# A change to a kernel

A Trainium2 kernel in Tile for eight cores. Each change is traced through the code before it is run; then its result is given, and at the end why.

## The inputs

From the reference program:

~~~python
kernel_name = 'mk_recurrent_d1_jaxref_r8_4da4af'
~~~

The reference program's inputs, by name, type and shape, before any split over the cores:

~~~text
L0_attn_x: bfloat16 [8, 512, 128]
L0_attn_Wkqv: bfloat16 [4, 128, 384]
L0_attn_Wm1: bfloat16 [4, 128, 256]
L0_attn_bm1: bfloat16 [4, 256]
L0_attn_Wm2: bfloat16 [4, 128, 128]
L0_attn_bm2: bfloat16 [4, 128]
L0_attn_gn_g: bfloat16 [4, 128]
L0_attn_gn_b: bfloat16 [4, 128]
L0_attn_Wf1: bfloat16 [4, 128, 256]
L0_attn_bf1: bfloat16 [4, 256]
L0_attn_Wf2: bfloat16 [4, 256, 128]
L0_attn_bf2: bfloat16 [4, 128]
L0_attn_ln_g: bfloat16 [4, 128]
L0_attn_ln_b: bfloat16 [4, 128]
L0_ffn_gate_w: bfloat16 [128, 8]
L0_ffn_w1: bfloat16 [8, 128, 512]
L0_ffn_b1: bfloat16 [8, 512]
L0_ffn_w2: bfloat16 [8, 512, 128]
L0_ffn_b2: bfloat16 [8, 128]
~~~

## The kernel

This version passes the check below.

~~~python
import numpy as np
import ml_dtypes
import concourse.bass as bass
import concourse.tile as tile
from concourse import mybir
from concourse.kernels.custom_comms.mesh import tile_mesh_allgather_device
from contextlib import ExitStack
BF = mybir.dt.bfloat16
FH = mybir.dt.float16
F32 = mybir.dt.float32
AF = mybir.ActivationFunctionType
OP = mybir.AluOpType
AX = mybir.AxisListType
L, S, D, NT, E = 4, 512, 128, 4, 8
ZS = 1.0 / 256.0
PS = 1.0 / 256.0
LATER = -20000
def input_shard_spec():
    return {"L0_attn_x": (("core_a", "core_b", "hbm"), None, None)}
def kernel(tc: tile.TileContext, ins: dict, outs: list) -> None:
    nc = tc.nc
    out = outs[0]
    V, A, P, T = nc.vector, nc.scalar, nc.gpsimd, nc.tensor
    eye = np.eye(128, dtype=np.float32)
    one = np.ones((128, 128), np.float32)
    cb_np = np.concatenate([eye, one, one / 65536.0, one / 128.0], 1).astype(ml_dtypes.bfloat16)
    epc = np.full((128, 1), np.sqrt(128 * 1e-5), np.float32)
    ch_np = np.concatenate([eye, np.triu(one) * ZS, eye - 1.0 / 128.0, np.ones((128, 256)), epc, np.zeros((128, 1))], 1).astype(np.float16)
    tok = np.arange(512, dtype=np.float32).reshape(4, 128).T
    rn_np = (1.0 + np.sqrt(tok)) * np.sqrt(128.0) * ZS
    desc_np = np.tile(np.arange(8, 0, -1, dtype=np.float32)[None, :], (128, 4))
    cf_np = np.concatenate([rn_np, np.full((128, 4), -0.5), np.full((128, 4), 1e-5), desc_np], 1).astype(np.float32)
    cb_d = nc.inline_tensor(cb_np, name="cb_d")
    ch_d = nc.inline_tensor(ch_np, name="ch_d")
    cf_d = nc.inline_tensor(cf_np, name="cf_d")
    EPSM = float(1e-5 * PS * PS)
    with ExitStack() as es:
        cp = es.enter_context(tc.sbuf_pool(name="const", bufs=1))
        wk = es.enter_context(tc.sbuf_pool(name="work", bufs=2))
        sm = es.enter_context(tc.sbuf_pool(name="small", bufs=4))
        dr = es.enter_context(tc.tile_pool(name="dr", bufs=1, space=bass.MemoryType.DRAM))
        ps = es.enter_context(tc.psum_pool(name="ps", bufs=6))
        pm = es.enter_context(tc.psum_pool(name="pm", bufs=2))
        def pst(shape, dt=F32, name="c"):
            return ps.tile(shape, dt, tag="c", name=name)
        def pmt(shape, dt=F32, name="m"):
            return pm.tile(shape, dt, tag="m", name=name)
        X = cp.tile([128, 4, 128], BF, name="X")
        nc.sync.dma_start(out=X[:], in_=ins["L0_attn_x"][0].rearrange("(t p) d -> p t d", p=128))
        cf = cp.tile([128, cf_np.shape[1]], F32, name="cf")
        nc.sync.dma_start(out=cf[:], in_=cf_d[:])
        ch = cp.tile([128, ch_np.shape[1]], FH, name="ch")
        nc.sync.dma_start(out=ch[:], in_=ch_d[:])
        cb = cp.tile([128, 512], BF, name="cb")
        nc.sync.dma_start(out=cb[:], in_=cb_d[:])
        wkqv = cp.tile([128, L, 384], BF, name="wkqv")
        nc.sync.dma_start(out=wkqv[:], in_=ins["L0_attn_Wkqv"].rearrange("l d f -> d l f"))
        wm1 = cp.tile([128, L, 256], BF, name="wm1")
        nc.sync.dma_start(out=wm1[:], in_=ins["L0_attn_Wm1"].rearrange("l d f -> d l f"))
        R = cp.tile([128, 128], BF, name="R")
        rows, r0 = {}, 0
        for nm in ["L0_attn_gn_g", "L0_attn_gn_b", "L0_attn_bf2", "L0_attn_ln_g", "L0_attn_ln_b", "L0_attn_bm2"]:
            P.dma_start(out=R[r0 : r0 + 4, :], in_=ins[nm][:, :])
            rows[nm] = r0
            r0 += 4
        NR = r0
        bm1r = cp.tile([1, L, 256], BF, name="bm1r")
        P.dma_start(out=bm1r[:], in_=ins["L0_attn_bm1"][:, :].unsqueeze(0))
        bm2r = cp.tile([1, L, 128], BF, name="bm2r")
        nc.sync.dma_start(out=bm2r[:], in_=ins["L0_attn_bm2"][:, :].unsqueeze(0))
        bf1r = cp.tile([1, L, 256], BF, name="bf1r")
        nc.sync.dma_start(out=bf1r[:], in_=ins["L0_attn_bf1"][:, :].unsqueeze(0))
        gw = cp.tile([128, 8], BF, name="gw")
        nc.sync.dma_start(out=gw[:], in_=ins["L0_ffn_gate_w"][:, :])
        wm2 = cp.tile([128, L, 128], BF, name="wm2")
        nc.sync.dma_start(out=wm2[:], in_=ins["L0_attn_Wm2"].rearrange("l d f -> d l f"))
        wf1 = cp.tile([128, L, 256], BF, name="wf1")
        nc.sync.dma_start(out=wf1[:], in_=ins["L0_attn_Wf1"].rearrange("l d f -> d l f"))
        wf2 = cp.tile([128, L, 2, 128], BF, name="wf2")
        nc.sync.dma_start(out=wf2[:], in_=ins["L0_attn_Wf2"].rearrange("l (h p) d -> p l h d", p=128))
        lgB = cp.tile([128, L, 128], BF, name="lgB")
        nc.sync.dma_start(out=lgB[:], in_=ins["L0_attn_ln_g"][:, :].partition_broadcast(128))
        lbB = cp.tile([128, L, 128], BF, name="lbB")
        nc.sync.dma_start(out=lbB[:], in_=ins["L0_attn_ln_b"][:, :].partition_broadcast(128))
        w1 = cp.tile([128, E, 128, 4], BF, name="w1")
        nc.sync.dma_start(out=w1[:].rearrange("p e f c -> p e (f c)"), in_=ins["L0_ffn_w1"].rearrange("e d f -> d e f"))
        w2 = cp.tile([128, E, 4, 128], BF, name="w2")
        nc.sync.dma_start(out=w2[:].rearrange("p e c d -> p e (c d)"), in_=ins["L0_ffn_w2"].rearrange("e (p c) d -> p e (c d)", p=128))
        b1r = cp.tile([8, 128, 4], BF, name="b1r")
        nc.sync.dma_start(out=b1r[:].rearrange("e f c -> e (f c)"), in_=ins["L0_ffn_b1"][:, :])
        b2r = cp.tile([8, 128], BF, name="b2r")
        nc.sync.dma_start(out=b2r[:], in_=ins["L0_ffn_b2"][:, :])
        identb, onesb, invN, inv128 = (cb[:, i * 128 : (i + 1) * 128] for i in range(4))
        ident, upper, cent = (ch[:, i * 128 : (i + 1) * 128] for i in range(3))
        ones1 = ch[0:1, 384:640]
        epsc = ch[0:1, 640:641]
        rn, nhalf, epst = cf[:, 0:4], cf[:, 4:8], cf[:, 8:12]
        desc = cf[:, 12:44].rearrange("p (t e) -> p t e", e=8)
        def rsqrt(dst, src, n):
            P.tensor_tensor(out=dst, in0=src, in1=nhalf[:, 0:n], op=OP.pow)
        mv0 = cp.tile([128, 4, 2], F32, name="mv0")
        for t in range(4):
            st = sm.tile([128, 6], F32, name="st0")
            V.bn_stats(out=st[:], in_=X[:, t, :])
            V.bn_aggr(out=mv0[:, t, :], in_=st[:])
        ve0 = sm.tile([128, 4], F32, name="ve0")
        V.tensor_tensor(out=ve0[:], in0=mv0[:, :, 1], in1=epst, op=OP.add)
        rstd0 = cp.tile([128, 4], F32, name="rstd0")
        rsqrt(rstd0[:], ve0[:], 4)
        def new_h():
            h = wk.tile([128, 4, 132], FH, name="htok")
            P.memset(h[:, :, 128:129], 1.0)
            return h
        htok = new_h()
        xnT = cp.tile([128, 512], FH, name="xnT")
        for hf in range(2):
            tp = pst([128, 2, 128], FH, "tp")
            for k in range(2):
                t = 2 * hf + k
                V.tensor_scalar(out=htok[:, t, 0:128], in0=X[:, t, :], scalar1=mv0[:, t, 0:1], scalar2=rstd0[:, t : t + 1], op0=OP.subtract, op1=OP.mult)
                T.transpose(tp[:, k, :], htok[:, t, 0:128], ident)
            A.activation(out=xnT[:, hf * 256 : hf * 256 + 256], in_=tp[:].rearrange("p t d -> p (t d)"), func=AF.Copy)
        pt_ps = pmt([128, 64], BF, "pt_ps")
        T.transpose(pt_ps[:, 0:NR], R[0:NR, :], identb[0:NR, 0:NR])
        PT = cp.tile([128, 32], F32, name="PT")
        V.tensor_copy(out=PT[:, 0:NR], in_=pt_ps[:, 0:NR])
        def par(nm, i):
            return PT[:, rows[nm] + i : rows[nm] + i + 1]
        AT, W1f, W2h, Wbar, Wf2c, bfr, gbb, b2c = [], [], [], [], [], [], [], []
        def prep_a(l):
            tpw = pmt([128, 3, 128], BF, "tpw")
            for i in range(3):
                T.transpose(tpw[:, i, :], wkqv[:, l, i * 128 : (i + 1) * 128], identb)
            wT = wk.tile([128, 3, 128], BF, name="wT")
            A.activation(out=wT[:], in_=tpw[:], func=AF.Copy)
            fold = pmt([128, 384], F32, "fold")
            T.matmul(fold[:, 0:128], lhsT=wT[:, 1, :], rhs=wT[:, 0, :], start=True, stop=True)
            T.matmul(fold[:, 128:384], lhsT=wT[:, 2, :], rhs=wm1[:, l, :], start=True, stop=True)
            fw = cp.tile([128, 384], FH, name=f"fw{l}")
            A.activation(out=fw[:], in_=fold[:], func=AF.Copy)
            AT.append(fw[:, 0:128])
            W1f.append(fw[:, 128:384])
        def prep_b(l):
            h2 = cp.tile([128, 128], BF, name=f"w2h{l}")
            ws = sm.tile([128, 1], F32, name="ws")
            V.tensor_scalar(out=h2[:], in0=wm2[:, l, :], scalar1=0.5, scalar2=0.0, op0=OP.mult, op1=OP.add, accum_out=ws[:])
            W2h.append(h2)
            wb = cp.tile([128, 128], BF, name=f"wb{l}")
            V.tensor_scalar(out=wb[:], in0=invN, scalar1=ws[:], scalar2=None, op0=OP.mult)
            Wbar.append(wb)
            rs = sm.tile([128, 2], F32, name="rs")
            V.tensor_reduce(out=rs[:], in_=wf2[:, l, :, :], axis=AX.X, op=OP.add)
            V.tensor_scalar(out=rs[:], in0=rs[:], scalar1=1.0 / 128, scalar2=None, op0=OP.mult)
            wc = cp.tile([128, 2, 128], FH, name=f"wf2c{l}")
            for h in range(2):
                V.tensor_scalar(out=wc[:, h, :], in0=wf2[:, l, h, :], scalar1=rs[:, h : h + 1], scalar2=None, op0=OP.subtract)
            Wf2c.append(wc)
            cc = cp.tile([128, 2], BF, name=f"b2c{l}")
            V.tensor_copy(out=cc[:, 0:1], in_=par("L0_attn_bf2", l))
            V.tensor_scalar(out=cc[:, 1:2], in0=par("L0_attn_bm2", l), scalar1=PS, scalar2=None, op0=OP.mult)
            b2c.append(cc)
            bp = pmt([1, 256], F32, "bp")
            T.matmul(bp[:], lhsT=cc[:, 0:1], rhs=wf1[:, l, :], start=True, stop=True)
            br = cp.tile([1, 256], FH, name=f"bfr{l}")
            V.tensor_tensor(out=br[:], in0=bf1r[:, l, :], in1=bp[:], op=OP.subtract)
            bfr.append(br)
            g = cp.tile([128, 1], F32, name=f"gbb{l}")
            V.tensor_tensor(out=g[:], in0=par("L0_attn_gn_b", l), in1=par("L0_attn_bf2", l), op=OP.add)
            gbb.append(g)
        b2s = cp.tile([1, L, 128], BF, name="b2s")
        V.tensor_scalar(out=b2s[:], in0=bm2r[:], scalar1=PS, scalar2=None, op0=OP.mult)
        prep_a(0)
        prep_b(0)
        fin = {}
        def evac(eng, dst, src):
            if eng is A:
                A.activation(out=dst, in_=src, func=AF.Copy)
            else:
                V.tensor_copy(out=dst, in_=src)
        def layer(l, hT, htok):
            last = l == L - 1
            HS = [slice(0, 256), slice(256, 512)]
            qT = wk.tile([128, 512], FH, name="qT")
            for hf in range(2):
                qp = pst([128, 256], F32, "qp")
                T.matmul(qp[:], lhsT=AT[l], rhs=hT[:, HS[hf]], start=True, stop=True)
                evac(A if hf == 0 else V, qT[:, HS[hf]], qp[:])
            Hp = pst([128, 3, 129], F32, "Hp")
            Hs = wk.tile([128, 3, 132], FH, name="Hs")
            for c in range(3):
                for t in range(c + 1):
                    T.matmul(Hp[:, c, :], lhsT=htok[:, t, 0:128], rhs=htok[:, t, 0:129], start=(t == 0), stop=(t == c))
            A.activation(out=Hs[:, :, 0:129], in_=Hp[:], func=AF.Copy, scale=ZS)
            hb = wk.tile([128, 512], FH, name="hb")
            for hf in range(2):
                V.tensor_scalar(out=hb[:, HS[hf]], in0=hT[:, HS[hf]], scalar1=gbb[l][:], scalar2=None, op0=OP.add)
            sT = wk.tile([128, 4, 128], FH, name="sT")
            for hf in range(2):
                sp = pst([128, 2, 128], F32, "sp")
                for k in range(2):
                    t = 2 * hf + k
                    sl = slice(t * 128, (t + 1) * 128)
                    T.matmul(sp[:, k, :], lhsT=hT[:, sl], rhs=qT[:, sl], start=True, stop=True)
                V.tensor_tensor(out=sT[:, 2 * hf : 2 * hf + 2, :], in0=sp[:], in1=upper.unsqueeze(1).to_broadcast([128, 2, 128]), op=OP.mult)
            zs = wk.tile([128, 4, 128], FH, name="zs")
            rT = wk.tile([128, 512], FH, name="rT")
            for hf in range(2):
                tq = pst([128, 2], F32, "tq")
                zp = pst([128, 2, 128], F32, "zp")
                for dst, c0, c1 in ((tq, 128, 129), (zp, 0, 128)):
                    for k in range(2):
                        t = 2 * hf + k
                        sl = slice(t * 128, (t + 1) * 128)
                        o = dst[:, k, :] if dst is zp else dst[:, k : k + 1]
                        if t:
                            T.matmul(o, lhsT=qT[:, sl], rhs=Hs[:, t - 1, c0:c1], start=True, stop=False)
                        T.matmul(o, lhsT=sT[:, t, :], rhs=htok[:, t, c0:c1], start=(t == 0), stop=True)
                c1_ = sm.tile([128, 2], F32, name="c1")
                V.tensor_tensor(out=c1_[:], in0=tq[:], in1=rn[:, 2 * hf : 2 * hf + 2], op=OP.max)
                cc = sm.tile([128, 2], F32, name="cc")
                V.scalar_tensor_tensor(out=cc[:], in0=tq[:], scalar=-1.0, in1=c1_[:], op0=OP.mult, op1=OP.max)
                rc = sm.tile([128, 2], F32, name="rc")
                V.reciprocal(out=rc[:], in_=cc[:])
                evac(A, zs[:, 2 * hf : 2 * hf + 2, :], zp[:])
                rp = pst([128, 2, 128], F32, "rp")
                for k in range(2):
                    t = 2 * hf + k
                    dg = wk.tile([128, 128], FH, name="dg", bufs=4)
                    V.tensor_scalar(out=dg[:], in0=ident, scalar1=rc[:, k : k + 1], scalar2=None, op0=OP.mult)
                    T.matmul(rp[:, k, :], lhsT=zs[:, t, :], rhs=dg[:], start=True, stop=True)
                evac(A if hf == 0 else V, rT[:, HS[hf]], rp[:].rearrange("p k i -> p (k i)"))
            pp = wk.tile([128, 512], FH, name="pp")
            pacc = sm.tile([128, 2], F32, name="pacc")
            pab = sm.tile([128, 2], BF, name="pab")
            ea = sm.tile([128, 2], F32, name="ea")
            eab = sm.tile([128, 2], BF, name="eab")
            mps = []
            mm = pst([128, 2], F32, "mm")
            for hf in range(2):
                ap_ = pst([128, 256], F32, "ap_")
                gp = pst([128, 256], F32, "gp")
                g2 = pst([128, 256], F32, "g2")
                for dst, h in ((ap_, 0), (gp, 1), (g2, 1)):
                    T.matmul(dst[:], lhsT=bm1r[:, l, h * 128 : h * 128 + 128], rhs=ones1, start=True, stop=False)
                for dst, h in ((ap_, 0), (gp, 1), (g2, 1)):
                    T.matmul(dst[:], lhsT=W1f[l][:, h * 128 : h * 128 + 128], rhs=rT[:, HS[hf]], start=False, stop=True)
                ab = wk.tile([128, 256], FH, name="ab")
                A.activation(out=ab[:], in_=ap_[:], func=AF.Copy, scale=PS)
                th = wk.tile([128, 256], FH, name="th")
                A.activation(out=th[:], in_=gp[:], func=AF.Tanh, scale=0.5)
                w = wk.tile([128, 256], FH, name="w")
                V.tensor_tensor(out=w[:], in0=g2[:], in1=ab[:], op=OP.mult)
                V.scalar_tensor_tensor(out=pp[:, HS[hf]], in0=th[:], scalar=1.0, in1=w[:], op0=OP.add, op1=OP.mult, accum_out=pacc[:, hf : hf + 1])
            for hf in range(2):
                mp = pst([128, 256], F32, "mp")
                T.matmul(mp[:], lhsT=b2s[:, l, :], rhs=ones1, start=True, stop=False)
                T.matmul(mp[:], lhsT=W2h[l][:], rhs=pp[:, HS[hf]], start=False, stop=True)
                mps.append(mp)
                sq = wk.tile([128, 256], BF, name="sq")
                A.activation(out=sq[:], in_=mp[:], func=AF.Square, accum_out=ea[:, hf : hf + 1])
            V.tensor_copy(out=pab[:], in_=pacc[:])
            T.matmul(mm[:, 0:1], lhsT=inv128, rhs=b2c[l][:, 1:2], start=True, stop=False)
            for hf in range(2):
                T.matmul(mm[:, 0:1], lhsT=Wbar[l][:], rhs=pab[:, hf : hf + 1], start=False, stop=(hf == 1))
            ms = sm.tile([128, 2], F32, name="ms")
            V.tensor_copy(out=ms[:, 0:1], in_=mm[:, 0:1])
            V.tensor_scalar(out=ms[:, 1:2], in0=ms[:, 0:1], scalar1=ms[:, 0:1], scalar2=EPSM, op0=OP.mult, op1=OP.subtract)
            V.tensor_copy(out=eab[:], in_=ea[:])
            m2 = pst([128, 1], F32, "m2")
            for hf in range(2):
                T.matmul(m2[:], lhsT=invN, rhs=eab[:, hf : hf + 1], start=(hf == 0), stop=(hf == 1))
            vv = sm.tile([128, 1], F32, name="vv")
            V.tensor_scalar(out=vv[:], in0=m2[:], scalar1=ms[:, 1:2], scalar2=None, op0=OP.subtract)
            rr = sm.tile([128, 1], F32, name="rr")
            rsqrt(rr[:], vv[:], 1)
            y = wk.tile([128, 512], FH, name="y")
            us = []
            for hf in range(2):
                u = wk.tile([128, 256], F32, name="u")
                V.tensor_scalar(out=u[:], in0=mps[hf][:], scalar1=ms[:, 0:1], scalar2=par("L0_attn_gn_g", l), op0=OP.subtract, op1=OP.mult)
                us.append(u)
            gl = [wk.tile([128, 512], FH, name=f"gl{h}") for h in range(2)]
            for hf in range(2):
                V.scalar_tensor_tensor(out=y[:, HS[hf]], in0=us[hf][:], scalar=rr[:], in1=hb[:, HS[hf]], op0=OP.mult, op1=OP.add)
            for hf in range(2):
                for h in range(2):
                    fp = pst([128, 256], F32, "fp")
                    T.matmul(fp[:], lhsT=bfr[l][:, h * 128 : (h + 1) * 128], rhs=ones1, start=True, stop=False)
                    T.matmul(fp[:], lhsT=wf1[:, l, h * 128 : (h + 1) * 128], rhs=y[:, HS[hf]], start=False, stop=True)
                    A.activation(out=gl[h][:, HS[hf]], in_=fp[:], func=AF.Gelu)
            nh = new_h() if not last else None
            hTn = wk.tile([128, 512], FH, name="hT") if not last else None
            dps = []
            for hf in range(2):
                dp = pst([128, 2, 129], F32, "dp")
                for k in range(2):
                    t = 2 * hf + k
                    sl = slice(t * 128, (t + 1) * 128)
                    if hf == 1:
                        T.matmul(dp[:, k, 128:129], lhsT=ones1[:, 0:128], rhs=epsc, start=True, stop=True)
                    T.matmul(dp[:, k, 0:128], lhsT=y[:, sl], rhs=cent, start=True, stop=False)
                    T.matmul(dp[:, k, 0:128], lhsT=gl[0][:, sl], rhs=Wf2c[l][:, 0, :], start=False, stop=False)
                    T.matmul(dp[:, k, 0:128], lhsT=gl[1][:, sl], rhs=Wf2c[l][:, 1, :], start=False, stop=True)
                dps.append(dp)
            for hf in range(2):
                dp = dps[hf]
                ve = sm.tile([128, 2], F32, name="ve")
                if hf == 0:
                    m4 = sm.tile([128, 2, 2], F32, name="m4")
                    for k in range(2):
                        s6 = sm.tile([128, 6], F32, name="s6")
                        V.bn_stats(out=s6[:], in_=dp[:, k, 0:128])
                        V.bn_aggr(out=m4[:, k, :], in_=s6[:])
                    V.tensor_scalar(out=ve[:], in0=m4[:, :, 1], scalar1=1e-5, scalar2=None, op0=OP.add)
                else:
                    for k in range(2):
                        sq = wk.tile([128, 129], BF, name="sq2")
                        A.activation(out=sq[:], in_=dp[:, k, :], func=AF.Square, scale=float(1.0 / np.sqrt(128.0)), accum_out=ve[:, k : k + 1])
                rs = sm.tile([128, 2], F32, name="rsd")
                rsqrt(rs[:], ve[:], 2)
                hs2 = slice(2 * hf, 2 * hf + 2)
                if not last:
                    xg = wk.tile([128, 2, 128], FH, name="xg")
                    V.tensor_tensor(out=xg[:], in0=dp[:, :, 0:128], in1=rs[:].unsqueeze(2).to_broadcast([128, 2, 128]), op=OP.mult)
                    tp = pst([128, 2, 128], FH, "tp")
                    for k in range(2):
                        T.transpose(tp[:, k, :], xg[:, k, :], ident)
                    tf = tp[:].rearrange("p t d -> p (t d)")
                    lg, lb = par("L0_attn_ln_g", l), par("L0_attn_ln_b", l)
                    if hf == 0:
                        A.activation(out=hTn[:, HS[hf]], in_=tf, func=AF.Identity, bias=lb, scale=lg)
                    else:
                        V.tensor_scalar(out=hTn[:, HS[hf]], in0=tf, scalar1=lg, scalar2=lb, op0=OP.mult, op1=OP.add)
                    xq = wk.tile([128, 2, 128], FH, name="xq")
                    V.tensor_tensor(out=xq[:], in0=xg[:], in1=lgB[:, l, :].unsqueeze(1).to_broadcast([128, 2, 128]), op=OP.mult)
                    P.tensor_tensor(out=nh[:, hs2, 0:128], in0=xq[:], in1=lbB[:, l, :].unsqueeze(1).to_broadcast([128, 2, 128]), op=OP.add)
                else:
                    xo = wk.tile([128, 2, 128], F32, name="xo")
                    for k in range(2):
                        V.scalar_tensor_tensor(out=xo[:, k, :], in0=dp[:, k, 0:128], scalar=rs[:, k : k + 1], in1=fin["G1"][:, 2 * hf + k, :], op0=OP.mult, op1=OP.mult)
                    V.tensor_tensor(out=fin["mine"][:, hs2, :], in0=xo[:], in1=fin["X1"][:, hs2, :], op=OP.add)
            return hTn, nh
        def moe():
            xp = pmt([128, 4, 128], BF, "xp")
            for t in range(4):
                T.transpose(xp[:, t, :], X[:, t, :], identb)
            xT = cp.tile([128, 512], BF, name="xT")
            A.activation(out=xT[:], in_=xp[:].rearrange("p t d -> p (t d)"), func=AF.Copy)
            lp = pmt([128, 5, 8], F32, "lp")
            for t in range(4):
                T.matmul(lp[:, t, :], lhsT=xT[:, t * 128 : (t + 1) * 128], rhs=gw[:], start=True, stop=True)
            T.matmul(lp[:, 4, :], lhsT=onesb, rhs=gw[:], start=True, stop=True)
            gsum = sm.tile([128, 8], F32, name="gsum")
            V.tensor_copy(out=gsum[:], in_=lp[:, 4, :])
            nm = sm.tile([128, 4], F32, name="nm")
            V.tensor_scalar(out=nm[:], in0=mv0[:, :, 0], scalar1=-1.0, scalar2=None, op0=OP.mult)
            lg = cp.tile([128, 4, 8], F32, name="lg")
            for t in range(4):
                V.scalar_tensor_tensor(out=lg[:, t, :], in0=gsum[:], scalar=nm[:, t : t + 1], in1=lp[:, t, :], op0=OP.mult, op1=OP.add)
            lm = sm.tile([128, 4], F32, name="lm")
            V.tensor_reduce(out=lm[:], in_=lg[:], axis=AX.X, op=OP.max)
            dd = cp.tile([128, 4, 8], F32, name="dd")
            V.tensor_tensor(out=dd[:], in0=lg[:], in1=lm[:].unsqueeze(2).to_broadcast([128, 4, 8]), op=OP.subtract)
            m8 = cp.tile([128, 4, 8], F32, name="m8")
            V.scalar_tensor_tensor(out=m8[:], in0=dd[:], scalar=0.0, in1=desc, op0=OP.is_ge, op1=OP.mult)
            fm = sm.tile([128, 4], F32, name="fm")
            V.tensor_reduce(out=fm[:], in_=m8[:], axis=AX.X, op=OP.max)
            sel = cp.tile([128, 4, 8], F32, name="sel")
            V.tensor_tensor(out=sel[:], in0=m8[:], in1=fm[:].unsqueeze(2).to_broadcast([128, 4, 8]), op=OP.is_equal)
            selb = cp.tile([128, 8, 4], BF, name="selb")
            V.tensor_copy(out=selb[:].rearrange("p e t -> p t e"), in_=sel[:])
            sp_ = pmt([32, 128], BF, "sp_")
            T.transpose(sp_[:], selb[:].rearrange("p e t -> p (e t)"), identb)
            sT32 = cp.tile([32, 128], BF, name="sT32")
            V.tensor_copy(out=sT32[:], in_=sp_[:])
            sd = dr.tile([8, 512], BF, name="sd")
            nc.sync.dma_start(out=sd[:, :].rearrange("e (t p) -> (e t) p", p=128), in_=sT32[:])
            selB = cp.tile([128, 8, 512], BF, name="selB")
            nc.sync.dma_start(out=selB[:], in_=sd[:, :].partition_broadcast(128))
            sel8 = cp.tile([8, 512], BF, name="sel8")
            nc.sync.dma_start(out=sel8[:], in_=sd[:, :])
            V.tensor_tensor(out=dd[:], in0=dd[:], in1=rstd0[:].unsqueeze(2).to_broadcast([128, 4, 8]), op=OP.mult)
            te = cp.tile([128, 4, 8], F32, name="te")
            A.activation(out=te[:], in_=dd[:], func=AF.Tanh, scale=0.5)
            dn = cp.tile([128, 4, 8], F32, name="dn")
            V.tensor_scalar(out=dn[:], in0=te[:], scalar1=-1.0, scalar2=1.0, op0=OP.mult, op1=OP.add)
            V.reciprocal(out=dn[:], in_=dn[:])
            V.scalar_tensor_tensor(out=dn[:], in0=te[:], scalar=1.0, in1=dn[:], op0=OP.add, op1=OP.mult)
            cw = cp.tile([128, 4], F32, name="cw")
            V.tensor_reduce(out=cw[:], in_=dn[:], axis=AX.X, op=OP.add)
            V.reciprocal(out=cw[:], in_=cw[:])
            hcw = cp.tile([128, 4], F32, name="hcw")
            V.tensor_scalar(out=hcw[:], in0=cw[:], scalar1=0.5, scalar2=None, op0=OP.mult)
            xm = cp.tile([128, 8, 512], FH, name="xm")
            for e in range(E):
                V.tensor_tensor(out=xm[:, e, :], in0=xnT[:], in1=selB[:, e, :], op=OP.mult)
            hm = cp.tile([128, 4, 512], FH, name="hm")
            for c in range(4):
                for hf in range(2):
                    hp = pmt([128, 256], F32, "hp")
                    sl = slice(hf * 256, hf * 256 + 256)
                    T.matmul(hp[:], lhsT=b1r[:, :, c], rhs=sel8[:, sl], start=True, stop=False)
                    for e in range(E):
                        T.matmul(hp[:], lhsT=w1[:, e, :, c], rhs=xm[:, e, sl], start=False, stop=(e == E - 1))
                    A.activation(out=hm[:, c, sl], in_=hp[:], func=AF.Gelu)
            yacc = cp.tile([128, 4, 128], F32, name="yacc")
            for e in range(E):
                for hf in range(2):
                    yp = pmt([128, 2, 128], F32, "yp")
                    ts = slice(2 * hf, 2 * hf + 2)
                    for k in range(2):
                        t = 2 * hf + k
                        for c in range(4):
                            T.matmul(yp[:, k, :], lhsT=hm[:, c, t * 128 : (t + 1) * 128], rhs=w2[:, e, c, :], start=(c == 0), stop=(c == 3))
                    if e == 0:
                        V.tensor_copy(out=yacc[:, ts, :], in_=yp[:])
                    else:
                        V.copy_predicated(yacc[:, ts, :], sel[:, ts, e].unsqueeze(2).to_broadcast([128, 2, 128]).bitcast(mybir.dt.uint32), yp[:])
            ff = cp.tile([128, 4, 128], F32, name="ff")
            gg = cp.tile([128, 4, 128], F32, name="gg")
            G1 = cp.tile([128, 4, 128], F32, name="G1")
            X1 = cp.tile([128, 4, 128], F32, name="X1")
            for t in range(4):
                bp2 = pmt([128, 128], F32, "bp2")
                T.matmul(bp2[:], lhsT=sel8[:, t * 128 : (t + 1) * 128], rhs=b2r[:], start=True, stop=True)
                V.tensor_tensor(out=ff[:, t, :], in0=yacc[:, t, :], in1=bp2[:], op=OP.add)
                tg = wk.tile([128, 128], F32, name="tg")
                A.activation(out=tg[:], in_=ff[:, t, :], func=AF.Tanh, scale=hcw[:, t : t + 1])
                V.tensor_scalar(out=ff[:, t, :], in0=ff[:, t, :], scalar1=hcw[:, t : t + 1], scalar2=None, op0=OP.mult)
                V.scalar_tensor_tensor(out=gg[:, t, :], in0=tg[:], scalar=1.0, in1=ff[:, t, :], op0=OP.add, op1=OP.mult)
                P.tensor_tensor(out=G1[:, t, :], in0=gg[:, t, :], in1=lgB[:, L - 1, :], op=OP.mult)
                P.tensor_tensor(out=X1[:, t, :], in0=gg[:, t, :], in1=lbB[:, L - 1, :], op=OP.mult)
                P.tensor_tensor(out=X1[:, t, :], in0=X1[:, t, :], in1=X[:, t, :], op=OP.add)
            fin.update(G1=G1, X1=X1)
        fin["mine"] = cp.tile([128, 4, 128], BF, name="mine")
        hT, htok = layer(0, xnT, htok)
        with tc.high_priority(offset=LATER):
            for l in range(1, L):
                prep_a(l)
                prep_b(l)
            moe()
        for l in range(1, L):
            hT, htok = layer(l, hT, htok)
        mine = fin["mine"]
        every = cp.tile([128, 8, 512], BF, name="every")
        tile_mesh_allgather_device(tc, every[:], mine[:].rearrange("p t d -> p (t d)"), "R p f -> S p R f", replica_groups=[list(range(8))])
        nc.sync.dma_start(out=out[:, :, :].rearrange("r (t p) d -> p r t d", p=128), in_=every[:].rearrange("p r (t d) -> p r t d", d=128))
~~~

## The check

Each version is built for the chip and then run in the instruction-level simulator with its race detector on. The run must end, and the outputs must be finite and agree with the reference within bounds. A version can fail by a data race, a semaphore race, a deadlock, NaN or inf, wrong values, a read of memory that it has not written, or a refusal by the build. The simulator fills memory that was never written with NaN and refuses most reads of bytes that still belong to an earlier tile. Tile gives a tile its slot at its first write; tiles of one tag take their slots in the order in which the code first writes them, while other ready work may be reordered; a deadlock over slots is found when the kernel is built. The race detector takes semaphore waits and drains, with what follows from them, as order. Queue order serves between TensorE's matmuls and transposes, except in the row-tile case below; on another engine it does not order a compute instruction's write after an earlier compute instruction's read, whatever the distance. It also counts as data races, when nothing orders them, two engines on one PSUM bank and 32-partition quadrant, reads included; two matmuls from different row tiles of one tiling mode into one bank and quadrant; and two Pool instructions in which different Q7 cores both read or both write the same 16 partitions, the cores being counted from each operand's start partition. A wait on an engine's compute instruction covers its earlier compute instructions. Most reads of SBUF or PSUM bytes last written under another tensor's name are refused, padding included.

## Change 1, to the kernel above

~~~diff
--- before.py
+++ after.py
@@ -3,7 +3,6 @@
 import concourse.bass as bass
 import concourse.tile as tile
 from concourse import mybir
-from concourse.kernels.custom_comms.mesh import tile_mesh_allgather_device
 from contextlib import ExitStack
 BF = mybir.dt.bfloat16
 FH = mybir.dt.float16
@@ -23,16 +22,20 @@
     V, A, P, T = nc.vector, nc.scalar, nc.gpsimd, nc.tensor
     eye = np.eye(128, dtype=np.float32)
     one = np.ones((128, 128), np.float32)
-    cb_np = np.concatenate([eye, one, one / 65536.0, one / 128.0], 1).astype(ml_dtypes.bfloat16)
-    epc = np.full((128, 1), np.sqrt(128 * 1e-5), np.float32)
-    ch_np = np.concatenate([eye, np.triu(one) * ZS, eye - 1.0 / 128.0, np.ones((128, 256)), epc, np.zeros((128, 1))], 1).astype(np.float16)
     tok = np.arange(512, dtype=np.float32).reshape(4, 128).T
     rn_np = (1.0 + np.sqrt(tok)) * np.sqrt(128.0) * ZS
     desc_np = np.tile(np.arange(8, 0, -1, dtype=np.float32)[None, :], (128, 4))
     cf_np = np.concatenate([rn_np, np.full((128, 4), -0.5), np.full((128, 4), 1e-5), desc_np], 1).astype(np.float32)
-    cb_d = nc.inline_tensor(cb_np, name="cb_d")
-    ch_d = nc.inline_tensor(ch_np, name="ch_d")
-    cf_d = nc.inline_tensor(cf_np, name="cf_d")
+    blob = np.concatenate(
+        [
+            eye.astype(ml_dtypes.bfloat16).view(np.uint16),
+            eye.astype(np.float16).view(np.uint16),
+            (np.triu(one) * ZS).astype(np.float16).view(np.uint16),
+            np.ascontiguousarray(cf_np).view(np.uint16),
+        ],
+        1,
+    )
+    c_d = nc.inline_tensor(np.ascontiguousarray(blob).view(np.float16), name="c_d")
     EPSM = float(1e-5 * PS * PS)
     with ExitStack() as es:
         cp = es.enter_context(tc.sbuf_pool(name="const", bufs=1))
@@ -46,32 +49,26 @@
         def pmt(shape, dt=F32, name="m"):
             return pm.tile(shape, dt, tag="m", name=name)
         X = cp.tile([128, 4, 128], BF, name="X")
-        nc.sync.dma_start(out=X[:], in_=ins["L0_attn_x"][0].rearrange("(t p) d -> p t d", p=128))
-        cf = cp.tile([128, cf_np.shape[1]], F32, name="cf")
-        nc.sync.dma_start(out=cf[:], in_=cf_d[:])
-        ch = cp.tile([128, ch_np.shape[1]], FH, name="ch")
-        nc.sync.dma_start(out=ch[:], in_=ch_d[:])
-        cb = cp.tile([128, 512], BF, name="cb")
-        nc.sync.dma_start(out=cb[:], in_=cb_d[:])
-        wkqv = cp.tile([128, L, 384], BF, name="wkqv")
-        nc.sync.dma_start(out=wkqv[:], in_=ins["L0_attn_Wkqv"].rearrange("l d f -> d l f"))
-        wm1 = cp.tile([128, L, 256], BF, name="wm1")
-        nc.sync.dma_start(out=wm1[:], in_=ins["L0_attn_Wm1"].rearrange("l d f -> d l f"))
-        R = cp.tile([128, 128], BF, name="R")
-        rows, r0 = {}, 0
-        for nm in ["L0_attn_gn_g", "L0_attn_gn_b", "L0_attn_bf2", "L0_attn_ln_g", "L0_attn_ln_b", "L0_attn_bm2"]:
-            P.dma_start(out=R[r0 : r0 + 4, :], in_=ins[nm][:, :])
-            rows[nm] = r0
-            r0 += 4
-        NR = r0
+        x_d = ins["L0_attn_x"][0]
+        nc.sync.dma_start(out=X[:], in_=x_d.rearrange("(t p) d -> p t d", p=128))
+        cst = cp.tile([128, blob.shape[1]], FH, name="cst")
+        nc.sync.dma_start(out=cst[:], in_=c_d[:])
+        wkqv = [cp.tile([128, n, 384], BF, name=f"wkqv{n}") for n in (1, L - 1)]
+        wm1 = [cp.tile([128, n, 256], BF, name=f"wm1{n}") for n in (1, L - 1)]
+        wkqv_d = ins["L0_attn_Wkqv"].rearrange("l d f -> d l f")
+        wm1_d = ins["L0_attn_Wm1"].rearrange("l d f -> d l f")
+        nc.sync.dma_start(out=wkqv[0][:], in_=wkqv_d[:, 0:1, :])
+        nc.sync.dma_start(out=wm1[0][:], in_=wm1_d[:, 0:1, :])
+        gw = cp.tile([128, 8], BF, name="gw")
+        nc.sync.dma_start(out=gw[:], in_=ins["L0_ffn_gate_w"][:, :])
+        XP = cp.tile([128, 4, 128], BF, name="XP")
+        nc.sync.dma_start(out=XP[:], in_=x_d.rearrange("(p k) d -> p k d", k=4))
         bm1r = cp.tile([1, L, 256], BF, name="bm1r")
-        P.dma_start(out=bm1r[:], in_=ins["L0_attn_bm1"][:, :].unsqueeze(0))
+        nc.sync.dma_start(out=bm1r[:], in_=ins["L0_attn_bm1"][:, :].unsqueeze(0))
         bm2r = cp.tile([1, L, 128], BF, name="bm2r")
         nc.sync.dma_start(out=bm2r[:], in_=ins["L0_attn_bm2"][:, :].unsqueeze(0))
         bf1r = cp.tile([1, L, 256], BF, name="bf1r")
         nc.sync.dma_start(out=bf1r[:], in_=ins["L0_attn_bf1"][:, :].unsqueeze(0))
-        gw = cp.tile([128, 8], BF, name="gw")
-        nc.sync.dma_start(out=gw[:], in_=ins["L0_ffn_gate_w"][:, :])
         wm2 = cp.tile([128, L, 128], BF, name="wm2")
         nc.sync.dma_start(out=wm2[:], in_=ins["L0_attn_Wm2"].rearrange("l d f -> d l f"))
         wf1 = cp.tile([128, L, 256], BF, name="wf1")
@@ -82,31 +79,39 @@
         nc.sync.dma_start(out=lgB[:], in_=ins["L0_attn_ln_g"][:, :].partition_broadcast(128))
         lbB = cp.tile([128, L, 128], BF, name="lbB")
         nc.sync.dma_start(out=lbB[:], in_=ins["L0_attn_ln_b"][:, :].partition_broadcast(128))
-        w1 = cp.tile([128, E, 128, 4], BF, name="w1")
-        nc.sync.dma_start(out=w1[:].rearrange("p e f c -> p e (f c)"), in_=ins["L0_ffn_w1"].rearrange("e d f -> d e f"))
-        w2 = cp.tile([128, E, 4, 128], BF, name="w2")
-        nc.sync.dma_start(out=w2[:].rearrange("p e c d -> p e (c d)"), in_=ins["L0_ffn_w2"].rearrange("e (p c) d -> p e (c d)", p=128))
-        b1r = cp.tile([8, 128, 4], BF, name="b1r")
-        nc.sync.dma_start(out=b1r[:].rearrange("e f c -> e (f c)"), in_=ins["L0_ffn_b1"][:, :])
-        b2r = cp.tile([8, 128], BF, name="b2r")
-        nc.sync.dma_start(out=b2r[:], in_=ins["L0_ffn_b2"][:, :])
-        identb, onesb, invN, inv128 = (cb[:, i * 128 : (i + 1) * 128] for i in range(4))
-        ident, upper, cent = (ch[:, i * 128 : (i + 1) * 128] for i in range(3))
-        ones1 = ch[0:1, 384:640]
-        epsc = ch[0:1, 640:641]
+        nc.sync.dma_start(out=wkqv[1][:], in_=wkqv_d[:, 1:L, :])
+        nc.sync.dma_start(out=wm1[1][:], in_=wm1_d[:, 1:L, :])
+        R = cp.tile([128, 128], BF, name="R")
+        identb = cst[:, 0:128].bitcast(BF)
+        ident, upper = cst[:, 128:256], cst[:, 256:384]
+        cf = cst[:, 384 : 384 + 88].bitcast(F32)
         rn, nhalf, epst = cf[:, 0:4], cf[:, 4:8], cf[:, 8:12]
         desc = cf[:, 12:44].rearrange("p (t e) -> p t e", e=8)
+        onesb = cp.tile([128, 128], BF, name="onesb")
+        invN = cp.tile([128, 128], BF, name="invN")
+        inv128 = cp.tile([128, 128], BF, name="inv128")
+        cent = cp.tile([128, 128], FH, name="cent")
+        ones1_t = cp.tile([1, 256], FH, name="ones1")
+        epsc_t = cp.tile([1, 1], FH, name="epsc")
+        ones1, epsc = ones1_t[:], epsc_t[:]
+        P.memset(ones1, 1.0)
+        P.memset(epsc, float(np.sqrt(128 * 1e-5)))
+        P.memset(onesb[:], 1.0)
+        P.memset(invN[:], 1.0 / 65536.0)
+        P.memset(inv128[:], 1.0 / 128.0)
         def rsqrt(dst, src, n):
             P.tensor_tensor(out=dst, in0=src, in1=nhalf[:, 0:n], op=OP.pow)
-        mv0 = cp.tile([128, 4, 2], F32, name="mv0")
-        for t in range(4):
-            st = sm.tile([128, 6], F32, name="st0")
-            V.bn_stats(out=st[:], in_=X[:, t, :])
-            V.bn_aggr(out=mv0[:, t, :], in_=st[:])
-        ve0 = sm.tile([128, 4], F32, name="ve0")
-        V.tensor_tensor(out=ve0[:], in0=mv0[:, :, 1], in1=epst, op=OP.add)
-        rstd0 = cp.tile([128, 4], F32, name="rstd0")
-        rsqrt(rstd0[:], ve0[:], 4)
+        def stats(x, name, ts):
+            m = cp.tile([128, len(ts), 2], F32, name=f"mv{name}")
+            for k, t in enumerate(ts):
+                st = sm.tile([128, 6], F32, name="st0")
+                V.bn_stats(out=st[:], in_=x[:, t, :])
+                V.bn_aggr(out=m[:, k, :], in_=st[:])
+            v = sm.tile([128, 4], F32, name="ve0")[:, 0 : len(ts)]
+            V.tensor_tensor(out=v, in0=m[:, :, 1], in1=epst[:, 0 : len(ts)], op=OP.add)
+            r = cp.tile([128, len(ts)], F32, name=f"rstd{name}")
+            rsqrt(r[:], v, len(ts))
+            return m, r
         def new_h():
             h = wk.tile([128, 4, 132], FH, name="htok")
             P.memset(h[:, :, 128:129], 1.0)
@@ -114,28 +119,44 @@
         htok = new_h()
         xnT = cp.tile([128, 512], FH, name="xnT")
         for hf in range(2):
+            mv0, rstd0 = stats(X, f"a{hf}", (2 * hf, 2 * hf + 1))
             tp = pst([128, 2, 128], FH, "tp")
             for k in range(2):
                 t = 2 * hf + k
-                V.tensor_scalar(out=htok[:, t, 0:128], in0=X[:, t, :], scalar1=mv0[:, t, 0:1], scalar2=rstd0[:, t : t + 1], op0=OP.subtract, op1=OP.mult)
+                V.tensor_scalar(out=htok[:, t, 0:128], in0=X[:, t, :], scalar1=mv0[:, k, 0:1], scalar2=rstd0[:, k : k + 1], op0=OP.subtract, op1=OP.mult)
                 T.transpose(tp[:, k, :], htok[:, t, 0:128], ident)
             A.activation(out=xnT[:, hf * 256 : hf * 256 + 256], in_=tp[:].rearrange("p t d -> p (t d)"), func=AF.Copy)
-        pt_ps = pmt([128, 64], BF, "pt_ps")
-        T.transpose(pt_ps[:, 0:NR], R[0:NR, :], identb[0:NR, 0:NR])
+        rows, NR = {}, 0
+        for nm in ["L0_attn_gn_g", "L0_attn_gn_b", "L0_attn_bf2", "L0_attn_ln_g", "L0_attn_ln_b", "L0_attn_bm2"]:
+            tc.keep_in_program_order(P.dma_start(out=R[NR : NR + 4, :], in_=ins[nm][:, :]))
+            rows[nm] = NR
+            NR += 4
+        w1 = cp.tile([128, E, 128, 4], BF, name="w1")
+        P.dma_start(out=w1[:].rearrange("p e f c -> p e (f c)"), in_=ins["L0_ffn_w1"].rearrange("e d f -> d e f"))
+        w2 = cp.tile([128, E, 4, 128], BF, name="w2")
+        P.dma_start(out=w2[:].rearrange("p e c d -> p e (c d)"), in_=ins["L0_ffn_w2"].rearrange("e (p c) d -> p e (c d)", p=128))
+        b1r = cp.tile([8, 128, 4], BF, name="b1r")
+        P.dma_start(out=b1r[:].rearrange("e f c -> e (f c)"), in_=ins["L0_ffn_b1"][:, :])
+        b2r = cp.tile([8, 128], BF, name="b2r")
+        P.dma_start(out=b2r[:], in_=ins["L0_ffn_b2"][:, :])
         PT = cp.tile([128, 32], F32, name="PT")
-        V.tensor_copy(out=PT[:, 0:NR], in_=pt_ps[:, 0:NR])
+        def params():
+            pt_ps = pmt([128, 64], BF, "pt_ps")
+            T.transpose(pt_ps[:, 0:NR], R[0:NR, :], identb[0:NR, 0:NR])
+            tc.keep_in_program_order(V.tensor_copy(out=PT[:, 0:NR], in_=pt_ps[:, 0:NR]))
+            V.tensor_scalar(out=cent[:], in0=ident, scalar1=-1.0 / 128.0, scalar2=None, op0=OP.add)
         def par(nm, i):
             return PT[:, rows[nm] + i : rows[nm] + i + 1]
         AT, W1f, W2h, Wbar, Wf2c, bfr, gbb, b2c = [], [], [], [], [], [], [], []
         def prep_a(l):
             tpw = pmt([128, 3, 128], BF, "tpw")
             for i in range(3):
-                T.transpose(tpw[:, i, :], wkqv[:, l, i * 128 : (i + 1) * 128], identb)
+                T.transpose(tpw[:, i, :], wkqv[l > 0][:, max(l - 1, 0), i * 128 : (i + 1) * 128], identb)
             wT = wk.tile([128, 3, 128], BF, name="wT")
             A.activation(out=wT[:], in_=tpw[:], func=AF.Copy)
             fold = pmt([128, 384], F32, "fold")
             T.matmul(fold[:, 0:128], lhsT=wT[:, 1, :], rhs=wT[:, 0, :], start=True, stop=True)
-            T.matmul(fold[:, 128:384], lhsT=wT[:, 2, :], rhs=wm1[:, l, :], start=True, stop=True)
+            T.matmul(fold[:, 128:384], lhsT=wT[:, 2, :], rhs=wm1[l > 0][:, max(l - 1, 0), :], start=True, stop=True)
             fw = cp.tile([128, 384], FH, name=f"fw{l}")
             A.activation(out=fw[:], in_=fold[:], func=AF.Copy)
             AT.append(fw[:, 0:128])
@@ -143,10 +164,10 @@
         def prep_b(l):
             h2 = cp.tile([128, 128], BF, name=f"w2h{l}")
             ws = sm.tile([128, 1], F32, name="ws")
-            V.tensor_scalar(out=h2[:], in0=wm2[:, l, :], scalar1=0.5, scalar2=0.0, op0=OP.mult, op1=OP.add, accum_out=ws[:])
+            tc.keep_in_program_order(V.tensor_scalar(out=h2[:], in0=wm2[:, l, :], scalar1=0.5, scalar2=0.0, op0=OP.mult, op1=OP.add, accum_out=ws[:]))
             W2h.append(h2)
             wb = cp.tile([128, 128], BF, name=f"wb{l}")
-            V.tensor_scalar(out=wb[:], in0=invN, scalar1=ws[:], scalar2=None, op0=OP.mult)
+            V.tensor_scalar(out=wb[:], in0=invN[:], scalar1=ws[:], scalar2=None, op0=OP.mult)
             Wbar.append(wb)
             rs = sm.tile([128, 2], F32, name="rs")
             V.tensor_reduce(out=rs[:], in_=wf2[:, l, :, :], axis=AX.X, op=OP.add)
@@ -168,9 +189,7 @@
             V.tensor_tensor(out=g[:], in0=par("L0_attn_gn_b", l), in1=par("L0_attn_bf2", l), op=OP.add)
             gbb.append(g)
         b2s = cp.tile([1, L, 128], BF, name="b2s")
-        V.tensor_scalar(out=b2s[:], in0=bm2r[:], scalar1=PS, scalar2=None, op0=OP.mult)
         prep_a(0)
-        prep_b(0)
         fin = {}
         def evac(eng, dst, src):
             if eng is A:
@@ -191,9 +210,6 @@
                 for t in range(c + 1):
                     T.matmul(Hp[:, c, :], lhsT=htok[:, t, 0:128], rhs=htok[:, t, 0:129], start=(t == 0), stop=(t == c))
             A.activation(out=Hs[:, :, 0:129], in_=Hp[:], func=AF.Copy, scale=ZS)
-            hb = wk.tile([128, 512], FH, name="hb")
-            for hf in range(2):
-                V.tensor_scalar(out=hb[:, HS[hf]], in0=hT[:, HS[hf]], scalar1=gbb[l][:], scalar2=None, op0=OP.add)
             sT = wk.tile([128, 4, 128], FH, name="sT")
             for hf in range(2):
                 sp = pst([128, 2, 128], F32, "sp")
@@ -229,6 +245,13 @@
                     V.tensor_scalar(out=dg[:], in0=ident, scalar1=rc[:, k : k + 1], scalar2=None, op0=OP.mult)
                     T.matmul(rp[:, k, :], lhsT=zs[:, t, :], rhs=dg[:], start=True, stop=True)
                 evac(A if hf == 0 else V, rT[:, HS[hf]], rp[:].rearrange("p k i -> p (k i)"))
+            if l == 0:
+                params()
+                prep_b(0)
+                tc.keep_in_program_order(V.tensor_scalar(out=b2s[:], in0=bm2r[:], scalar1=PS, scalar2=None, op0=OP.mult))
+            hb = wk.tile([128, 512], FH, name="hb")
+            for hf in range(2):
+                V.tensor_scalar(out=hb[:, HS[hf]], in0=hT[:, HS[hf]], scalar1=gbb[l][:], scalar2=None, op0=OP.add)
             pp = wk.tile([128, 512], FH, name="pp")
             pacc = sm.tile([128, 2], F32, name="pacc")
             pab = sm.tile([128, 2], BF, name="pab")
@@ -259,7 +282,7 @@
                 sq = wk.tile([128, 256], BF, name="sq")
                 A.activation(out=sq[:], in_=mp[:], func=AF.Square, accum_out=ea[:, hf : hf + 1])
             V.tensor_copy(out=pab[:], in_=pacc[:])
-            T.matmul(mm[:, 0:1], lhsT=inv128, rhs=b2c[l][:, 1:2], start=True, stop=False)
+            T.matmul(mm[:, 0:1], lhsT=inv128[:], rhs=b2c[l][:, 1:2], start=True, stop=False)
             for hf in range(2):
                 T.matmul(mm[:, 0:1], lhsT=Wbar[l][:], rhs=pab[:, hf : hf + 1], start=False, stop=(hf == 1))
             ms = sm.tile([128, 2], F32, name="ms")
@@ -268,7 +291,7 @@
             V.tensor_copy(out=eab[:], in_=ea[:])
             m2 = pst([128, 1], F32, "m2")
             for hf in range(2):
-                T.matmul(m2[:], lhsT=invN, rhs=eab[:, hf : hf + 1], start=(hf == 0), stop=(hf == 1))
+                T.matmul(m2[:], lhsT=invN[:], rhs=eab[:, hf : hf + 1], start=(hf == 0), stop=(hf == 1))
             vv = sm.tile([128, 1], F32, name="vv")
             V.tensor_scalar(out=vv[:], in0=m2[:], scalar1=ms[:, 1:2], scalar2=None, op0=OP.subtract)
             rr = sm.tile([128, 1], F32, name="rr")
@@ -295,10 +318,10 @@
                 dp = pst([128, 2, 129], F32, "dp")
                 for k in range(2):
                     t = 2 * hf + k
-                    sl = slice(t * 128, (t + 1) * 128)
+                    sl = slice(t, 512, 4) if last else slice(t * 128, (t + 1) * 128)
                     if hf == 1:
                         T.matmul(dp[:, k, 128:129], lhsT=ones1[:, 0:128], rhs=epsc, start=True, stop=True)
-                    T.matmul(dp[:, k, 0:128], lhsT=y[:, sl], rhs=cent, start=True, stop=False)
+                    T.matmul(dp[:, k, 0:128], lhsT=y[:, sl], rhs=cent[:], start=True, stop=False)
                     T.matmul(dp[:, k, 0:128], lhsT=gl[0][:, sl], rhs=Wf2c[l][:, 0, :], start=False, stop=False)
                     T.matmul(dp[:, k, 0:128], lhsT=gl[1][:, sl], rhs=Wf2c[l][:, 1, :], start=False, stop=True)
                 dps.append(dp)
@@ -338,22 +361,23 @@
                     xo = wk.tile([128, 2, 128], F32, name="xo")
                     for k in range(2):
                         V.scalar_tensor_tensor(out=xo[:, k, :], in0=dp[:, k, 0:128], scalar=rs[:, k : k + 1], in1=fin["G1"][:, 2 * hf + k, :], op0=OP.mult, op1=OP.mult)
-                    V.tensor_tensor(out=fin["mine"][:, hs2, :], in0=xo[:], in1=fin["X1"][:, hs2, :], op=OP.add)
+                    V.tensor_tensor(out=fin["mine"][hf][:], in0=xo[:], in1=fin["X1"][:, hs2, :], op=OP.add)
             return hTn, nh
-        def moe():
+        def route():
             xp = pmt([128, 4, 128], BF, "xp")
             for t in range(4):
-                T.transpose(xp[:, t, :], X[:, t, :], identb)
+                T.transpose(xp[:, t, :], XP[:, t, :], identb)
             xT = cp.tile([128, 512], BF, name="xT")
             A.activation(out=xT[:], in_=xp[:].rearrange("p t d -> p (t d)"), func=AF.Copy)
             lp = pmt([128, 5, 8], F32, "lp")
             for t in range(4):
                 T.matmul(lp[:, t, :], lhsT=xT[:, t * 128 : (t + 1) * 128], rhs=gw[:], start=True, stop=True)
-            T.matmul(lp[:, 4, :], lhsT=onesb, rhs=gw[:], start=True, stop=True)
+            T.matmul(lp[:, 4, :], lhsT=onesb[:], rhs=gw[:], start=True, stop=True)
+            mvp, rstdp = stats(XP, "p", (0, 1, 2, 3))
             gsum = sm.tile([128, 8], F32, name="gsum")
             V.tensor_copy(out=gsum[:], in_=lp[:, 4, :])
             nm = sm.tile([128, 4], F32, name="nm")
-            V.tensor_scalar(out=nm[:], in0=mv0[:, :, 0], scalar1=-1.0, scalar2=None, op0=OP.mult)
+            V.tensor_scalar(out=nm[:], in0=mvp[:, :, 0], scalar1=-1.0, scalar2=None, op0=OP.mult)
             lg = cp.tile([128, 4, 8], F32, name="lg")
             for t in range(4):
                 V.scalar_tensor_tensor(out=lg[:, t, :], in0=gsum[:], scalar=nm[:, t : t + 1], in1=lp[:, t, :], op0=OP.mult, op1=OP.add)
@@ -379,7 +403,7 @@
             nc.sync.dma_start(out=selB[:], in_=sd[:, :].partition_broadcast(128))
             sel8 = cp.tile([8, 512], BF, name="sel8")
             nc.sync.dma_start(out=sel8[:], in_=sd[:, :])
-            V.tensor_tensor(out=dd[:], in0=dd[:], in1=rstd0[:].unsqueeze(2).to_broadcast([128, 4, 8]), op=OP.mult)
+            V.tensor_tensor(out=dd[:], in0=dd[:], in1=rstdp[:].unsqueeze(2).to_broadcast([128, 4, 8]), op=OP.mult)
             te = cp.tile([128, 4, 8], F32, name="te")
             A.activation(out=te[:], in_=dd[:], func=AF.Tanh, scale=0.5)
             dn = cp.tile([128, 4, 8], F32, name="dn")
@@ -391,9 +415,17 @@
             V.reciprocal(out=cw[:], in_=cw[:])
             hcw = cp.tile([128, 4], F32, name="hcw")
             V.tensor_scalar(out=hcw[:], in0=cw[:], scalar1=0.5, scalar2=None, op0=OP.mult)
+            fin.update(sel=sel, selB=selB, sel8=sel8, hcw=hcw)
+        def moe():
+            sel, selB, sel8, hcw = (fin[k] for k in ("sel", "selB", "sel8", "hcw"))
             xm = cp.tile([128, 8, 512], FH, name="xm")
             for e in range(E):
-                V.tensor_tensor(out=xm[:, e, :], in0=xnT[:], in1=selB[:, e, :], op=OP.mult)
+                V.tensor_tensor(
+                    out=xm[:, e, :].rearrange("d (k p) -> d k p", k=4),
+                    in0=xnT[:].rearrange("d (p k) -> d k p", k=4),
+                    in1=selB[:, e, :].rearrange("d (k p) -> d k p", k=4),
+                    op=OP.mult,
+                )
             hm = cp.tile([128, 4, 512], FH, name="hm")
             for c in range(4):
                 for hf in range(2):
@@ -430,9 +462,11 @@
                 V.scalar_tensor_tensor(out=gg[:, t, :], in0=tg[:], scalar=1.0, in1=ff[:, t, :], op0=OP.add, op1=OP.mult)
                 P.tensor_tensor(out=G1[:, t, :], in0=gg[:, t, :], in1=lgB[:, L - 1, :], op=OP.mult)
                 P.tensor_tensor(out=X1[:, t, :], in0=gg[:, t, :], in1=lbB[:, L - 1, :], op=OP.mult)
-                P.tensor_tensor(out=X1[:, t, :], in0=X1[:, t, :], in1=X[:, t, :], op=OP.add)
+                P.tensor_tensor(out=X1[:, t, :], in0=X1[:, t, :], in1=XP[:, t, :], op=OP.add)
             fin.update(G1=G1, X1=X1)
-        fin["mine"] = cp.tile([128, 4, 128], BF, name="mine")
+        fin["mine"] = [cp.tile([128, 2, 128], BF, name=f"mine{i}") for i in range(2)]
+        with tc.high_priority(offset=-150):
+            route()
         hT, htok = layer(0, xnT, htok)
         with tc.high_priority(offset=LATER):
             for l in range(1, L):
@@ -442,6 +476,14 @@
         for l in range(1, L):
             hT, htok = layer(l, hT, htok)
         mine = fin["mine"]
-        every = cp.tile([128, 8, 512], BF, name="every")
-        tile_mesh_allgather_device(tc, every[:], mine[:].rearrange("p t d -> p (t d)"), "R p f -> S p R f", replica_groups=[list(range(8))])
-        nc.sync.dma_start(out=out[:, :, :].rearrange("r (t p) d -> p r t d", p=128), in_=every[:].rearrange("p r (t d) -> p r t d", d=128))
+        every = [cp.tile([128, 8, 256], BF, name=f"every{i}") for i in range(2)]
+        with tc.collective(replica_groups=[list(range(8))], shared_outs=[every[0][:], every[1][:]], sems=2) as cc:
+            for i in range(2):
+                cc.remote_dma_broadcast_einops(every[i][:], mine[i][:].rearrange("p t d -> p (t d)"), remote_sem=cc.sems[i], repeat="R p f -> S p R f")
+            for i in range(2):
+                cc.wait_inc(cc.sems[i], 16, acquire=[every[i][:]])
+        for i in range(2):
+            nc.sync.dma_start(
+                out=out[:, :, :].rearrange("r (p k) d -> p r k d", k=4)[:, :, 2 * i : 2 * i + 2, :],
+                in_=every[i][:].rearrange("p r (k d) -> p r k d", d=128),
+            )
~~~

### Trace

1. Hunks in order, without judgement.
 - The mesh import goes. The three constant tensors become one `blob`: bf16 eye, fp16 eye, scaled triu and `cf_np`, viewed as fp16.
 - Loads: `cst` replaces `cf`, `ch`, `cb`. `wkqv` and `wm1` become lists of two tiles (1 and 3 layers). `XP` is new, token `4p+k` on partition p. The `R` loads move later on the Pool queue, and the expert loads move from sync to the Pool queue; `bm1r` moves to sync.
 - `onesb`, `invN`, `inv128`, `ones1`, `epsc` come from Pool memsets. `cent` is computed on VectorE.
 - `stats()` replaces the mean/variance loop, per half and again for `XP`.
 - `params()`, `prep_b(0)`, `b2s` and `hb` move into the layer after `rT`. Some instructions are wrapped in `tc.keep_in_program_order`.
 - The last layer's `sl` is strided. `mine` is two tiles.
 - `moe` splits into `route` and `moe`. `xm` is permuted.
 - The gather becomes `tc.collective` with two broadcasts and two semaphores.

2. Are the blob's offsets right? Widths are 128+128+128+88 = 472 halves, since `cf_np` has 4+4+4+32 = 44 fp32 columns. `identb` is 0:128, `ident` 128:256, `upper` 256:384, and `cst[:, 384 : 384 + 88].bitcast(F32)` gives 44 columns. Its byte offset in the row is 768, a multiple of 4, so the alignment the Trainium skill asks of an operand start holds relative to the tile start. `nhalf` is cf 4:8, `epst` 8:12, `desc` 12:44 as 4x8. All agree with the concatenation.

3. Can viewing fp32 bytes as fp16 give NaN? The low half of some `rn` value may well have a bit pattern 0x7Cxx or higher. No engine instruction reads those columns as fp16; `rn` goes through the F32 view, and the load `out=cst[:], in_=c_d[:]` is fp16 to fp16 with no cast, so bytes pass unchanged. Whether a finite check is applied to a DMA's own data is not in the printed lines. This stays a small residue. The first 128 columns are finite either way (0x3F80 or 0).

4. The memset constants. Old `cb` held 1, 1/65536 and 1/128, all exact in bf16, and the memsets give the same. `epsc` is rounded to fp16 by the `[1,1]` FH tile as before. `cent` is `ident` plus -1/128: 0.9921875 and -0.0078125, as before. All targets are SBUF, where GpSimd may write. `cent` is written in `params()` during layer 0, and first read at `rhs=cent[:]` in the same layer, later. Written before read, under its own name.

5. `stats`. For hf=0, ts=(0,1): `m` is [128,2,2], `v` is the first 2 columns of `ve0`, and `rsqrt` uses n=2. For hf=1, ts=(2,3), with names `mva1` and `rstda1`, so the bufs=1 tiles do not share. The consumers now use index `k`, matching. For `XP` ts has four entries and `rstdp` is [128,4], as its broadcast to [128,4,8] needs. `st0` is taken 2+2+4 times on 4 slots, each released after its `bn_aggr`; no holder waits on a later one.

6. Weight lists. `wkqv[l > 0][:, max(l - 1, 0), ...]`: l=0 reads tile 0 index 0; l=1 reads tile 1 index 0, which is layer 1 from `wkqv_d[:, 1:L, :]`; l=3 reads index 2, the last of three. The names `wkqv1`, `wkqv3`, `wm11`, `wm13` are distinct from all others, including `w1`. Bounds hold.

7. Moved parameter work. Is anything read before it is created? In layer 0, before the inserted block, only `AT[0]` is needed, and `prep_a(0)` has appended it. Then `params()` fills `PT`; `prep_b(0)` appends `W2h`, `Wbar`, `Wf2c`, `bfr`, `gbb`, `b2c`; then `b2s`; then `hb` reads `gbb[l]`. The `mp` matmul reads `b2s` afterwards. For l=1..3 the lists are extended before `layer(1, ...)`. `rows` is complete with NR=24 before `params` is called, and rows 0..23 of `R` are all loaded before the transpose of `R[0:NR, :]`. Closed by the order of these calls.

8. Slots and deadlock. Order on tag "m" (2 slots): tpw0, fold0, xp, lp, sp_, pt_ps, bp0, then tpw1 and onward. Does `route` need anything from a later "m" tile or from layer 0? Its inputs are `XP`, `gw`, `onesb`, `identb` and constants. So even at offset -150 it can always finish, and `pt_ps` gets a slot. `lp` is read by `gsum` and four `lg` instructions, all in `route`. Nothing in `params` or `prep_b(0)` feeds backwards. Tag "c" keeps its sequence in the layer; the insertion takes only "m" tiles. The body of `keep_in_program_order` is unseen, but edges that follow program order cannot form a cycle with dependencies that follow it too, and a slot-wait consistent with that order was found above. For `prep_b(1..3)` the wrapped instruction comes after layer 0 and before layer 1, consistent again.

9. Token permutation. Is it the same everywhere? `XP[p,k]` is token 4p+k. `selb` transposed gives rows (e t), so `sd[e, k*128+p]` refers to token 4p+k. `xm` at column k*128+p takes `xnT[:, 4p+k]` through `"d (p k) -> d k p"`, matched to `selB` at k*128+p. `hm` keeps that column order; `yp[:, k, :]` uses columns t*128..t*128+127, so partition p is token 4p+t, matching `sel[:, ts, e]`. `sel8` slices agree, as do `hcw`, `ff`, `G1` and `X1`, the last adding `XP`.

10. Last layer: `slice(t, 512, 4)` gives 128 columns, t=0: 0..508, t=3: 3..511, as stationary operand, partition step untouched. Output row p is token 4p+t, matching `G1[:, 2 * hf + k, :]`. Earlier layers keep contiguous slices, so `nh` and `hTn` are in the old order that causality needs. `last` selects properly.

11. The output: `"r (p k) d -> p r k d"` with k 2i..2i+1 receives `every[i]`, [128,8,256] as k d. hf=0 writes `mine[0]` (k 0,1), hf=1 `mine[1]` (k 2,3). Correct and disjoint.

12. The collective. Each rank sends [128,256] to slot R of every peer's `every[i]`; the semaphores are separate per half, as the Trainium skill asks for transfers in flight. The wait is 16, with `acquire=[every[i][:]]` before the output store. Is 16 the full count from eight senders? That would be two increments per sender, which fits 16 DMA engines divided over eight destinations; the lines of the helper are left out and the Trainium skill does not say. Both destinations are listed in `shared_outs`.

13. Pool queue loads: `w1` has 1024 runs of 1 KiB, and `w2` likewise, about 64 per engine each, modest. Two DMAs never write the same bytes: the `R` rows are disjoint. Every new Pool memset, like the `rsqrt` operands, starts at partition 0, so core assignments agree. New elementwise `xm` views have equal shapes [128,4,128].

14. Weighing: no fault is found in the traced lines. The residues are the wait count 16 in unseen helper code and the fp16 view of fp32 constants. The riskiest new access is the read of `every[i]` by the output DMA, closed by `cc.wait_inc(cc.sems[i], 16, acquire=[every[i][:]])`. A pass is forecast.

Verdict before the run: it passes the check (chance of passing: 77 in 100).

### Result

The version produced NaN or inf.

~~~text
concourse.bass_interp.WorkerFailure: Worker process crashed during simulation: 1 (exit code 1), 2 (exit code 1), 5 (exit code 1), 6 (exit code 1), 7 (exit code 1)
Worker 1 raised bass_rust.NonfiniteError: c_d has 11 nan elements, 0.01820709745762712%
(The other workers' errors are in this exception's `raised`, and on stderr.)
~~~

## Trying a fix

Step 3 named this fault and left it as a residue. `c_d`, viewed with `np.float16`, holds 128 x 472 = 60416 elements; 11 nan are 0.018207 percent. Only low halves of `rn` can supply them. A repair needs a finite view of the same bytes: float32 supplies it and keeps one load.

~~~diff
--- before.py
+++ after.py
@@ -36,5 +36,5 @@
         1,
     )
-    c_d = nc.inline_tensor(np.ascontiguousarray(blob).view(np.float16), name="c_d")
+    c_d = nc.inline_tensor(np.ascontiguousarray(blob).view(np.float32), name="c_d")
     EPSM = float(1e-5 * PS * PS)
     with ExitStack() as es:
@@ -52,5 +52,5 @@
         x_d = ins["L0_attn_x"][0]
         nc.sync.dma_start(out=X[:], in_=x_d.rearrange("(t p) d -> p t d", p=128))
-        cst = cp.tile([128, blob.shape[1]], FH, name="cst")
+        cst = cp.tile([128, blob.shape[1] // 2], F32, name="cst")
         nc.sync.dma_start(out=cst[:], in_=c_d[:])
         wkqv = [cp.tile([128, n, 384], BF, name=f"wkqv{n}") for n in (1, L - 1)]
@@ -83,7 +83,7 @@
         nc.sync.dma_start(out=wm1[1][:], in_=wm1_d[:, 1:L, :])
         R = cp.tile([128, 128], BF, name="R")
-        identb = cst[:, 0:128].bitcast(BF)
-        ident, upper = cst[:, 128:256], cst[:, 256:384]
-        cf = cst[:, 384 : 384 + 88].bitcast(F32)
+        identb = cst[:, 0:64].bitcast(BF)
+        ident, upper = cst[:, 64:128].bitcast(FH), cst[:, 128:192].bitcast(FH)
+        cf = cst[:, 192:236]
         rn, nhalf, epst = cf[:, 0:4], cf[:, 4:8], cf[:, 8:12]
         desc = cf[:, 12:44].rearrange("p (t e) -> p t e", e=8)
~~~

The 236 float32 columns are finite: pairs of halves 0, 0x3F80, 0x3C00 or 0x1C00 make normal or subnormal values, and `cf_np` is finite. Byte offsets 0, 256, 512 and 768 and the tile size stay as they were. New is a `bitcast` from 4 bytes to 2, which must double the last count. The later code, including the collective, has yet to be shown correct by a run. A pass is likely. Chance of passing: 84 in 100.

The patched version passed the check.

The run confirms that the float32 view passes and that the `bitcast` from 4 bytes to 2 works; the patched version was not run on a chip. The three edits were tested only together. The patch only quiets the check: bytes, byte offsets and the single load are the same, and nothing of the change is given up. The forecast's "normal or subnormal values" leaves out zero, which two 0 halves make. The try's "A repair needs a finite view of the same bytes" is too strict: a float32 tensor of its own for `cf_np`, as before the change, would also keep `c_d` finite, at the price of a second load (not run).

## Why change 1 failed

The deciding rule is that the simulator tests most operands that an instruction reads, and what a `dma_start` reads, in the dtype of the view through which it is read. The load reads `c_d[:]` as fp16, with no bitcast, so `c_d` fails although its only reader is a DMA that casts nothing. Before the change `cf_np` had its own fp32 tensor, and the bf16 and fp16 constants had theirs, so each was tested under its real dtype.

On a chip the DMA copies fp16 to fp16 without a cast and `cf` is read only through an F32 view, so only the checker objects (not run).

The trace in hindsight. Step 3 reached the place and let it go: "No engine instruction reads those columns as fp16". It rested on typed engine reads and a DMA without a cast, and left the check on the DMA's data as "a small residue". The check lists "NaN or inf" among the failures, and `c_d` and `cst` were both declared fp16. The arithmetic was within reach: 512 irregular low halves, about one in 32 with all five exponent bits set, give roughly 16 NaN or inf patterns, nearly all of them NaN; the run counted 11 NaN. The step's range "0x7Cxx or higher" was also wrong: the non-finite fp16 patterns are 0x7C00 to 0x7FFF and 0xFC00 to 0xFFFF, while 0x8000 to 0xFBFF are finite.

Step 14's "no fault is found in the traced lines" was therefore wrong, and it ranked the `every[i]` read as riskiest. Step 12 left 16 open; each of eight senders adds 2, which gives 16, and the patched version passed with that count. Its account through DMA engines shared over destinations was a guess, and `cc.wait_inc` here only declares the count, holding this core's later reads and writes of `every[i]`.

To carry over. When constants of several dtypes are packed into one inline tensor, work out the bit patterns under the dtype of each view through which it is read, which is the declared one where the read takes no bitcast: a few hundred low halves of irregular fp32 values typed as fp16 will almost surely contain NaNs, and this simulator rejects them even if only a DMA copies them under that dtype.
